# A change to a kernel

A Trainium2 kernel in raw Bass. Each change is traced through the code before it is run; then its result is given, and at the end why.

## The inputs

From the reference program:

~~~python
kernel_name = 'mk_gnn_preln_d1_gnn_r8_358d78'
_drawn_inputs = setup_inputs
def setup_inputs(seed: int=0):
    np.random.seed(seed)
    _w = jnp.asarray
    def _rec_inputs():
        import jax
        import jax.numpy as jnp
        _gk = jax.random.key(seed)
        x = -4.129e-05 + 1 * jax.random.normal(jax.random.fold_in(_gk, 1), (6250, 128), jnp.float32)
        src = jax.random.randint(jax.random.fold_in(_gk, 2), (200000,), 0, 6250, jnp.int32)
        dst = jax.random.randint(jax.random.fold_in(_gk, 3), (200000,), 0, 6250, jnp.int32)
        _o = jnp.argsort(dst, stable=True)
        src = src[_o]
        dst = dst[_o]
        edge_type_16 = jax.random.randint(jax.random.fold_in(_gk, 12), (200000,), 0, 16, jnp.int32)
        return (x, src, dst, edge_type_16)
    x, src, dst, edge_type_16 = _rec_inputs()
    def _L0_gnn_setup():
        import jax, jax.numpy as jnp
        import numpy as np
        N_NODES = 6250
        N_REL = 16
        EMB = 128
        N_BASES = 16
        N_EDGES = 125000
        key = jax.random.key(seed)
        ks = jax.random.split(key, 9)
        src = jax.random.randint(ks[0], (N_EDGES,), 0, N_NODES)
        rel = jax.random.randint(ks[1], (N_EDGES,), 0, N_REL)
        dst = jax.random.randint(ks[2], (N_EDGES,), 0, N_NODES)
        embeddings = jax.random.normal(ks[3], (N_NODES, EMB), dtype=jnp.float32)
        tokeys = jax.random.normal(ks[4], (EMB, EMB), dtype=jnp.float32) / np.sqrt(EMB)
        toqueries = jax.random.normal(ks[5], (EMB, EMB), dtype=jnp.float32) / np.sqrt(EMB)
        relations = jax.random.normal(ks[6], (N_REL, EMB), dtype=jnp.float32)
        comps = jax.random.normal(ks[7], (N_REL, N_BASES), dtype=jnp.float32) / np.sqrt(N_BASES)
        bases_w = jax.random.normal(ks[8], (N_BASES, EMB, EMB), dtype=jnp.float32) / np.sqrt(EMB)
        return {'src': src, 'rel': rel, 'dst': dst, 'embeddings': embeddings, 'tokeys': tokeys, 'toqueries': toqueries, 'relations': relations, 'comps': comps, 'bases_w': bases_w}
    _L0_gnn_all = _L0_gnn_setup()
    _L0_gnn_in = {k: v for k, v in _L0_gnn_all.items() if k in ('tokeys', 'toqueries', 'relations', 'comps', 'bases_w')}
    del _L0_gnn_all
    return {'x': x, 'src': src, 'dst': dst, 'edge_type_16': edge_type_16, 'L0_gnn_tokeys': _L0_gnn_in['tokeys'], 'L0_gnn_toqueries': _L0_gnn_in['toqueries'], 'L0_gnn_relations': _L0_gnn_in['relations'], 'L0_gnn_comps': _L0_gnn_in['comps'], 'L0_gnn_bases_w': _L0_gnn_in['bases_w']}
def setup_inputs(seed=0):
    import zlib
    import numpy as np
    out = dict(_drawn_inputs(seed))
    spreads = {}
    factors = {}
    for name, (base, spread) in spreads.items():
        noise = np.random.default_rng([zlib.crc32(name.encode()), seed]).standard_normal(out[name].shape)
        drawn = base * np.exp(spread * noise) if base else spread * noise
        out[name] = jnp.asarray(drawn.astype(out[name].dtype))
    for name, factor in factors.items():
        out[name] = (out[name] * factor).astype(out[name].dtype)
    return out
~~~

## The kernel

This version passes the check below. Parts that the changes do not touch are left out, as marked.

~~~python
from contextlib import ExitStack
import concourse.bass as bass
from concourse import mybir
from concourse.alu_op_type import AluOpType as ALU
ACT = mybir.ActivationFunctionType
AX = mybir.AxisListType
F32 = mybir.dt.float32
F16 = mybir.dt.float16
BF16 = mybir.dt.bfloat16
I32 = mybir.dt.int32
P = 128
EMB = 128
EPS = 1e-5
def program(nc, x, src, dst, rel, tokeys, toqueries, relations, comps, bases_w, out):
    N = x.shape[0]
    E = src.shape[0]
    R = relations.shape[0]
    NBASE = comps.shape[1]
    assert R == 16 and NBASE == 16 and x.shape[1] == EMB
    NB = -(-N // P)
    LASTN = N - (NB - 1) * P
    EP = 125
    NCOL = E // EP
    TC = 32
    NCH = NCOL // TC
    assert E == EP * NCOL and NCOL == NCH * TC
    WIN = 128
    G = 36
# ... lines 29 to 35 stand in the diff
    SENT = HOLE << 11
    ZROWS = max(N, HOLE + 1) * R + 2 * R
    EK = EP // 16 * 16
    Z = nc.dram_tensor("Z_messages", (ZROWS, EMB), F32, kind="Internal").ap()
    stream = nc.dram_tensor("bucket_streams", (NREC // P, P), F32, kind="Internal").ap()
    with ExitStack() as ctx:
        def sb(name, shape, dt):
            return ctx.enter_context(nc.sbuf_tensor(name, shape, dt))
        def sem(name):
            return ctx.enter_context(nc.semaphore(name))
        bank = [ctx.enter_context(nc.psum_tensor(f"bank{i}", [P, 512], F32)) for i in range(8)]
        arena = sb("arena", [P, 3 * G * EMB], F32)
        Q = P // NBASE
        bases = arena[:, 0:EMB * EMB // Q].rearrange("p (h j) -> p h j", j=EMB)
        Gbuf = [arena[:, p * G * EMB:(p + 1) * G * EMB].rearrange("p (k i) -> p k i", k=G) for p in range(2)]
        OW = arena[:, 2 * G * EMB:3 * G * EMB].rearrange("p (k n) -> p k n", k=G)
        marks = arena[0:NB, 2 * G * EMB:3 * G * EMB]
        stage = sb("stage", [P, 8192], F32)
        raw = [stage[0:EP, k * NCOL:(k + 1) * NCOL].bitcast(I32) for k in range(5)]
# ... lines 55 to 57 left out
        OHN = [stage[:, p * G * 64:(p + 1) * G * 64].bitcast(BF16).rearrange("p (k n) -> p k n", k=G) for p in range(2)]
# ... lines 59 to 70 left out
        gen_br = gen_br_flat.rearrange("p (b r) -> p b r", r=R)
        X = sb("X", [P, NB, EMB], F32)
        stats = sb("stats", [P, NB, 6], F32)
# ... lines 74 to 79 stand in the diff
        lo2 = sb("lo2", [EP, NCOL, 2], F16)
        iotaB = sb("iotaB", [EP, NBP], F16)
        iotaS = sb("iotaS", [EP, WIN], F16)
# ... lines 83 to 87 left out
        before16 = sb("before16", [EP, EP], F16)
        ones16 = sb("ones16", [EP, 1], F16)
        OHB = [sb(f"OHB{p}", [EP, TC, NBP], F16) for p in range(2)]
# ... lines 91 to 97 stand in the diff
        PAY = [pay_all[0:EP, p, :].rearrange("p (t x b) -> p t x b", t=TC, x=2) for p in range(2)]
        late = pay_all[:, :, :].rearrange("p a b -> p (a b)")
        ORT = late[:, 0:G // 2 * P].bitcast(BF16).rearrange("p (k e) -> p k e", e=P)
        BD = late[:, G // 2 * P:G // 2 * P + 2 * P].bitcast(BF16).rearrange("p (t n) -> p t n", t=2)
        own8 = late[:, G // 2 * P + 2 * P:G // 2 * P + 2 * P + 16 * P].bitcast(F32).rearrange("p (t n) -> p t n", t=8)
# ... lines 103 to 109 stand in the diff
        wload = sb("wload", [P, 2, EMB], F32)
        rload = sb("rload", [R, EMB + NBASE], F32)
        KQT = sb("KQT", [P, 2, EMB], F32)
# ... lines 113 to 120 left out
        H = sb("H", [P, EMB], F32)
# ... lines 122 to 131 left out
        RL = [sb(f"RL{p}", [G, P], F32) for p in range(2)]
        RI = sb("RI", [P, G], I32)
        IDX = [sb(f"IDX{p}", [P, G], I32) for p in range(2)]
        NLI = sb("NLI", [P, 2, G], I32)
        NLF = sb("NLF", [P, G], BF16)
        INV = sb("INV", [P, G], F32)
        RRF = sb("RRF", [P, G], BF16)
        OHR = [sb(f"OHR{p}", [P, G, R], BF16) for p in range(2)]
# ... lines 140 to 143 left out
        ORD = sb("ORD", [P, G, 4, R], BF16)
# ... lines 145 to 150 left out
        gen_bucket, gen_bw = small[:, 0:NB], small[:, 64:64 + NB]
        gen_r, gen_we = small[:, 128:128 + R], small[:, 160:161]
        gen_node = PR[0][0:EP, :]
# ... lines 154 to 160 stand in the diff
            pool_go pe_go iota_p
            g_edges g_prep g_mask g_cnt_mm g_counted g_idx g_rows g_turn_mm g_turned g_lk g_own g_msg
            g_sum_mm g_added g_out g_stored""".split()
        s = {n: sem("s_" + n) for n in names}
        zst = [s["zst0"], s["zst1"]]
# ... lines 166 to 171 stand in the diff
            return ap.unsqueeze(1).broadcast_to([ap.shape[0], n, *ap.shape[1:]])
        def pairs(ap):
            return ap.rearrange("p (c two) -> p c two", two=2)
        def over_pairs(ap, n):
            return ap.unsqueeze(2).broadcast_to([ap.shape[0], ap.shape[1], n, 2])
        PT = TC // 4
        PIECES = [(2, 2 * NBP), (1, 0), (7, 0), (0, 0)]
        NCOUNT = bank[2][0:NB, 508:509]
        S2, S4, S8, S16, ALL = 0, 16, 24, 28, 30
# ... lines 181 to 193 left out
        def dyn(i):
            return not isinstance(i, int)
        block = ctx.enter_context(nc.Block())
        @block.sync
        def _(sp):
            ev = lambda a: a.rearrange("(p c) -> p c", p=EP)
# ... lines 200 to 214 stand in the diff
                sp.dma_start(zr, ZS[par][0:n, :]).then_inc(zst[par], 16)
            LOW = (HOLE - 1) // P // 2
            with sp.Fori(0, LOW) as j:
                store_z(j * 2, 0, 0)
                store_z(j * 2 + 1, 1, 0)
            with sp.Fori(LOW, (NB - 1) // 2) as j:
                store_z(j * 2, 0, 2)
                store_z(j * 2 + 1, 1, 2)
            store_z(NB - 1, 0, 2, LASTN)
            sp.wait_ge(s["scat"], NCH * 16)
            sp.wait_ge(s["nt_row"], 1)
            bad = sp.value_load(ROWI[0:1, 3 * NB:3 * NB + 1], min_val=0, max_val=16 * NB)
            with sp.If(bad < 1):
                def bucket(b, par):
                    if dyn(b) or b < NB:
                        if dyn(b) or b >= 2:
                            sp.wait_ge(s["rl_t"], b - 1)
                        sp.dma_start(RL[par][:, :], stream[bass.ds(b * (STRIDE // P), G), :]).then_inc(rl[par], 16)
                    if dyn(b) or b >= 2:
                        store_out(b - 2, par)
                def store_out(b, par, n=P):
                    sp.wait_ge(s["o"], b + 1)
                    sp.dma_start(out[bass.ds(b * P, n), :], O[par][0:n, :]).then_inc(ost[par], 16)
                bucket(0, 0)
                bucket(1, 1)
                with sp.Fori(0, (NB - 1) // 2 - 1) as j:
# ... lines 241 to 244 left out
                store_out(NB - 1, 0, LASTN)
                sp.wait_ge(ost[0], 16 * ((NB + 1) // 2))
                sp.wait_ge(ost[1], 16 * (NB // 2))
            with sp.If(bad > 0):
                sp.wait_ge(zst[0], 16 * ((NB + 1) // 2))
                sp.wait_ge(zst[1], 16 * (NB // 2))
                for k, a in enumerate((src, dst, rel)):
                    sp.dma_start(raw[k], ev(a)).then_inc(s["g_edges"], 16)
                sp.wait_ge(s["g_out"], 1)
                sp.dma_start(out[0:(NB - 1) * P, :].rearrange("(b p) i -> p b i", p=P), X[:, 0:NB - 1, :])\
                    .then_inc(s["g_stored"], 16)
                sp.dma_start(out[(NB - 1) * P:N, :], X[0:LASTN, NB - 1, :]).then_inc(s["g_stored"], 16)
                sp.wait_ge(s["g_stored"], 32)
        @block.gpsimd
        def _(pool):
            g = nc.gpsimd
            g.memset(X[:, NB - 1, :], 0.0)
            g.memset(zrow[:, :], 0.0)
            g.drain().then_inc(s["const"], 1)
            g.iota(iotaB[:], [[1, NBP]], base=0, channel_multiplier=0, allow_small_or_imprecise_dtypes=True)
# ... lines 265 to 267 left out
            g.memset(ident4k[:], 0.0)
            g.memset(ident16[:], 0.0)
# ... lines 270 to 276 stand in the diff
            g.iota(PARI[:, 0:1], [[0, 1]], base=0, channel_multiplier=1)
            g.memset(epsc[:], EPS)
            g.iota(POSI[:], [[0, 1]], base=0, channel_multiplier=STRIDE)
            g.drain().then_inc(s["const"], 1)
            pool.wait_ge(s["const"], 2)
            g.tensor_copy(POS[:, 0:1], POSI[:])
# ... lines 283 to 285 left out
            g.affine_select(out=spread[:], in_=spread[:], compare_op=ALU.not_equal, fill=1.0, base=0,
                            pattern=[[1, NBASE], [0, Q]], channel_multiplier=-1)
            g.affine_select(out=before16[:], in_=before16[:], compare_op=ALU.is_gt, fill=0.0, base=0,
                            pattern=[[1, EP]], channel_multiplier=-1)
            g.affine_select(out=upto16[:], in_=upto16[:], compare_op=ALU.is_ge, fill=0.0, base=0,
# ... lines 291 to 301 stand in the diff
                if dyn(i) or i >= 1:
                    pool.wait_ge(s["scat"], i * 16)
                else:
                    pool.wait_ge(s["marks_st"], 16)
                pool.sem_inc(s["pool_go"], 1)
                g.indirect_dma_start(stream, bass.IndirectOffsetOnAxis(IDXW[par][:, 0:1], 1), REC[par][:], None)\
                    .then_inc(s["scat"], 16)
            def key_query(i, par):
                pool.wait_ge(s["so_sb"], i + 1)
                if dyn(i) or i >= 2:
                    pool.wait_ge(s["rec_mm"], i - 1)
                g.tensor_tensor(PR[par][:], SO[:, 0:P], SO[:, P:2 * P], ALU.mult).then_inc(s["prod"], 1)
# ... lines 314 to 320 stand in the diff
            pool.wait_ge(zst[1], 16 * (NB // 2))
            pool.wait_ge(s["zrow"], 16)
            pool.wait_ge(s["nt_row"], 1)
            bad = pool.value_load(ROWI[0:1, 3 * NB:3 * NB + 1], min_val=0, max_val=16 * NB)
            with pool.If(bad < 1):
                def gather(b, par):
                    n = pool.value_load(ROWI[0:1, bass.ds(b, 1)], min_val=FLOOR, max_val=G)
# ... lines 328 to 330 left out
                    pool.sem_inc(s["pool_go"], 1)
                    def tile(k):
                        g.indirect_dma_start(Gbuf[par][:, k, :], None, Z, bass.IndirectOffsetOnAxis(IDX[par][:, k:k + 1], 0))\
                            .then_inc(gat[par], 16)
                    def tail(k):
                        with pool.If(n > k):
                            tile(k)
                            if k + 1 < G:
# ... lines 339 to 349 left out
            with pool.If(bad > 0):
                with pool.Fori(0, NCOL) as t:
                    pool.wait_ge(s["g_idx"], t + 1)
                    pool.sem_inc(s["pool_go"], 1)
                    g.indirect_dma_start(gen_rows, None, Z, bass.IndirectOffsetOnAxis(gen_idx, 0))\
                        .then_inc(s["g_rows"], 16)
        @block.vector
        def _(dve):
            v = nc.vector
            cnt = {}
            def chain(ins, name):
                cnt[name] = cnt.get(name, 0) + 1
                ins.then_inc(s[name], 1)
# ... lines 363 to 382 stand in the diff
            chain(v.tensor_scalar(qmask[:], iotaN[:, 0:Q], stats[:, 0, 0:1], None, ALU.is_equal), "edge")
# ... lines 384 to 389 stand in the diff
                    dve.wait_ge(s["pf"], i * 4 - 4)
                v.tensor_tensor(OHB[par][:].rearrange("p t (c two) -> p t c two", two=2), over_b(pairs(iotaB[:]), TC),
# ... lines 392 to 407 stand in the diff
                v.bn_aggr(mv[:, b, :], stats[:, b, :]).then_inc(s["varr"], 1)
# ... lines 409 to 439 stand in the diff
                v.tensor_copy(RK2[:], RK16[:].unsqueeze(2).broadcast_to([EP, TC, 2])).then_inc(s["rk"], 1)
                dve.wait_ge(s["rk"], i + 1)
                if dyn(i) or i >= 2:
# ... lines 443 to 475 stand in the diff
            chain(v.tensor_scalar(NT[:, 1:2], NTI[:, 1:2], float(FLOOR), None, ALU.max), "nt")
            chain(v.tensor_scalar(PARI[:, 1:2], PARI[:, 0:1], 1, None, ALU.bitwise_and), "nt")
            chain(v.tensor_tensor(NT[:, 3:4], NT[:, 1:2], PARI[:, 1:2], ALU.mult), "nt")
            chain(v.tensor_tensor(NT[:, 2:3], NT[:, 1:2], NT[:, 3:4], ALU.subtract), "nt")
            chain(v.tensor_scalar(NT[:, 4:5], MX[:], float(WIN), None, ALU.is_gt), "nt")
            chain(v.tensor_scalar(NT[:, 5:6], NT[:, 0:1], float(BCAP), None, ALU.is_ge), "nt")
            chain(v.tensor_tensor(NT[:, 4:5], NT[:, 4:5], NT[:, 5:6], ALU.max), "nt")
# ... lines 483 to 486 left out
            with dve.If(bad < 1):
                def records(b):
# ... lines 489 to 492 left out
                    v.tensor_copy(RI[:], bank[3][:, 0:G]).then_inc(s["ri"], 1)
                def tables(b, par):
                    dve.wait_ge(s["ri"], b + 1)
                    if dyn(b) or b >= 1:
                        dve.wait_ge(s["rrf"], b)
                    v.tensor_scalar(NLI[:, 0, :], RI[:], 127, None, ALU.bitwise_and).then_inc(s["dec"], 1)
                    v.tensor_scalar(NLI[:, 1, :], RI[:], 7, R - 1, ALU.logical_shift_right, ALU.bitwise_and)\
                        .then_inc(s["dec"], 1)
                    v.tensor_scalar(INV[:], RI[:], float(SENT), float(R), ALU.is_equal, ALU.mult).then_inc(s["inv"], 1)
# ... lines 502 to 507 left out
                    v.tensor_tensor(RRF[:], NLI[:, 1, :], INV[:], ALU.add).then_inc(s["rrf"], 1)
# ... lines 509 to 512 left out
                        dve.wait_ge(s["ord"], b - 1)
                    v.tensor_tensor(OHR[par][:], over_b(iotaP[:, 0:R], G), over_t(RRF[:], R), ALU.is_equal)\
                        .then_inc(s["ohr"], 1)
                    v.tensor_tensor(OHN[par], over_b(iotaP, G), over_t(NLF[:], P), ALU.is_equal)\
                        .then_inc(s["ohn"], 1)
                def gather_index(b, par):
                    if dyn(b) or b >= 2:
                        dve.wait_ge(s["acc"], b - 1)
                    v.tensor_scalar(IDX[par][:], RI[:], 7, None, ALU.logical_shift_right).then_inc(s["idx"], 1)
                def own_counts(b):
                    dve.wait_ge(s["cnt"], b + 1)
                    if dyn(b) or b >= 1:
                        dve.wait_ge(s["cx"], b)
                    for h in range(2):
                        v.tensor_tensor(own8[:, 4 * h:4 * h + 4, :], bank[h][:, :].rearrange("p (t n) -> p t n", t=4),
                                        over_t(T8[:, 4 * h:4 * h + 4], P), ALU.mult).then_inc(s["cm"], 1)
# ... lines 529 to 531 left out
                    v.tensor_copy(VR[:], V[:, bass.ds(b, 1), :].broadcast_to([P, 8, R])).then_inc(s["vr"], 1)
                    v.tensor_reduce(CX[:], own8.rearrange("p t n -> p n t"), AX.X, ALU.add).then_inc(s["cx"], 1)
                def weights(b, par):
# ... lines 535 to 540 left out
                    link(v.tensor_tensor(WC[:, 1, :], VT, WC[:, 0, :], ALU.mult), 2)
                    link(v.reciprocal(WC[:, 2, :], WC[:, 1, :]), 3)
                    link(v.tensor_tensor(WC[:, 3, :], VT, WC[:, 2, :], ALU.mult), 4)
                    link(v.tensor_copy(W3[:, 0, :], WC[:, 3, :]), 5)
                    link(v.tensor_tensor(WC[:, 4, :], WC[:, 3, :], W3[:, 0, :], ALU.subtract), 6)
                    link(v.tensor_copy(W3[:, 1, :], WC[:, 4, :]), 7)
                    link(v.tensor_tensor(WC[:, 5, :], WC[:, 4, :], W3[:, 1, :], ALU.subtract), 8)
                    link(v.tensor_scalar(WC[:, 0, :], WC[:, 5, :], X3[:, 2:3], None, ALU.mult), 9)
                    link(v.scalar_tensor_tensor(out=WC[:, 1, :], in0=W3[:, 1, :], scalar=X3[:, 1:2], in1=WC[:, 0, :],
                                                op0=ALU.mult, op1=ALU.add), 10)
                    if dyn(b) or b >= 1:
                        dve.wait_ge(s["lk"], b * 5)
                    for h in range(2):
                        half = slice(64 * h, 64 * h + 64)
                        v.scalar_tensor_tensor(out=BD[half, h, :], in0=W3[half, 0, :], scalar=X3[half, 0:1],
                                               in1=WC[half, 1, :], op0=ALU.mult, op1=ALU.add).then_inc(s["bd"], 1)
                def weighted_onehot(b, par):
                    if dyn(b) or b >= 1:
                        dve.wait_ge(s["acc"], b)
                    for k in range(5):
                        dve.wait_ge(s["lk"], b * 5 + k + 1)
                        for h in range(2 if k < 4 else 1):
                            n = 8 * k + 4 * h
                            v.tensor_tensor(OW[:, n:n + 4, :], OHN[par][:, n:n + 4, :],
                                            bank[LKB[k % 2][h]][:, :].rearrange("p (t n) -> p t n", t=4), ALU.mult)\
                                .then_inc(s["ow"], 1)
                def finish(b, par):
# ... lines 568 to 570 left out
                    v.scalar_tensor_tensor(out=O[par][:], in0=bank[2][:, 0:EMB], scalar=0.0,
                                           in1=X[:, bass.ds(b, 1), :].rearrange("p a i -> p (a i)"), op0=ALU.max, op1=ALU.add)\
                        .then_inc(s["o"], 1)
                def stepb(b, par, o_total):
# ... lines 575 to 584 left out
                    if dyn(b) or b + 1 < NB:
                        gather_index(b + 1, 1 - par)
# ... lines 587 to 595 left out
                v.tensor_reduce(CX[:, 0:R], identt.rearrange("p t r -> p r t"), AX.X, ALU.add).then_inc(s["masks"], 1)
                v.tensor_reduce(T8[:], identt, AX.X, ALU.add).then_inc(s["masks"], 1)
                dve.wait_ge(s["masks"], 2)
                v.tensor_copy(RS[:], over_b(CX[:, 0:R], 8)).then_inc(s["iota_p"], 1)
# ... lines 600 to 607 stand in the diff
                    stepb(j * 2, 0, j * 16 - 16)
                    stepb(j * 2 + 1, 1, j * 16)
                for b in (NB - 1, NB):
                    stepb(b, b % 2, (b // 2 - 1 + b % 2) * 16)
            with dve.If(bad > 0):
                dve.wait_ge(s["marks_st"], 16)
                dve.wait_ge(s["g_edges"], 48)
                chain(v.tensor_scalar(raw[3], raw[0], P - 1, None, ALU.bitwise_and), "g_prep")
                chain(v.tensor_copy(gen_nloc, raw[3]), "g_prep")
                chain(v.tensor_scalar(raw[3], raw[1], 12, 1, ALU.logical_shift_right, ALU.logical_shift_left), "g_prep")
                chain(v.tensor_tensor(raw[4], raw[1], raw[3], ALU.add), "g_prep")
                chain(v.tensor_scalar(raw[4], raw[4], 4, None, ALU.logical_shift_left), "g_prep")
                chain(v.tensor_tensor(raw[3], raw[4], raw[2], ALU.bitwise_or), "g_prep")
                chain(v.tensor_copy(gen_rel, raw[2]), "g_prep")
                chain(v.memset(gen_cnt, 0.0), "g_prep")
                chain(v.memset(gen_acc, 0.0), "g_prep")
                dve.sem_inc(s["g_counted"], 2)
                dve.sem_inc(s["g_added"], 2)
                def masks(t, base):
                    v.tensor_scalar(gen_node, iotaN[0:EP, :], gen_nloc[:, bass.ds(t, 1)], None, ALU.is_equal)\
                        .then_inc(s["g_mask"], 1)
                    v.tensor_tensor(gen_bucket, iotaB[:, 0:NB], q2[:, bass.ds(t, 1), 0].broadcast_to([EP, NB]), ALU.is_equal)\
                        .then_inc(s["g_mask"], 1)
                    v.tensor_scalar(gen_r, iotaN[0:EP, 0:R], gen_rel[:, bass.ds(t, 1)], None, ALU.is_equal)\
                        .then_inc(s["g_mask"], 1)
                    dve.wait_ge(s["g_mask"], base + 3)
                    v.tensor_tensor(gen_br, over_t(gen_bucket, R), over_b(gen_r, NB), ALU.mult).then_inc(s["g_mask"], 1)
                    dve.wait_ge(s["g_mask"], base + 4)
                with dve.Fori(0, NCOL) as t:
                    masks(t, t * 4)
                    dve.wait_ge(s["g_cnt_mm"], t + 1)
                    for k in range(2):
                        v.tensor_tensor(gen_cnt_half[k], gen_cnt_half[k], bank[k][:, 0:HALF], ALU.add)\
# ... lines 641 to 643 left out
                chain(v.tensor_scalar(gen_cnt, gen_cnt, 1.0, None, ALU.max), "g_prep")
                chain(v.tensor_tensor(gen_cnt, gen_cnt, gen_v, ALU.mult), "g_prep")
                chain(v.reciprocal(gen_w, gen_cnt), "g_prep")
                chain(v.tensor_tensor(gen_w, gen_w, gen_v, ALU.mult), "g_prep")
                with dve.Fori(0, NCOL) as t:
                    v.tensor_copy(gen_idx, raw[3][:, bass.ds(t, 1)]).then_inc(s["g_idx"], 1)
                    masks(t, t * 4 + 4 * NCOL)
                    dve.wait_ge(s["g_lk"], t + 1)
                    for k in range(2):
                        v.tensor_tensor(gen_picked[:, k * HALF:(k + 1) * HALF], bank[k][0:EP, 0:HALF],
                                        gen_br_flat[:, k * HALF:(k + 1) * HALF], ALU.mult).then_inc(s["g_own"], 1)
                    dve.wait_ge(s["g_own"], t * 4 + 2)
                    v.tensor_reduce(gen_we, gen_picked, AX.X, ALU.add).then_inc(s["g_own"], 1)
                    dve.wait_ge(s["g_own"], t * 4 + 3)
                    v.tensor_scalar(gen_bw, gen_bucket, gen_we, None, ALU.mult).then_inc(s["g_own"], 1)
                    dve.wait_ge(s["g_own"], t * 4 + 4)
                    dve.wait_ge(s["g_rows"], t * 16 + 16)
                    v.tensor_tensor(gen_msg, over_t(gen_bw, EMB), over_b(gen_rows, NB), ALU.mult).then_inc(s["g_msg"], 1)
                    for k in range(GCH):
# ... lines 663 to 665 left out
                        v.tensor_tensor(part, part, bank[2 + k % 2][:, 0:n], ALU.add).then_inc(s["g_added"], 1)
                    dve.wait_ge(s["g_added"], t * GCH + GCH + 2)
                v.scalar_tensor_tensor(out=X[:].rearrange("p b i -> p (b i)"), in0=gen_acc, scalar=0.0,
                                       in1=X[:].rearrange("p b i -> p (b i)"), op0=ALU.max, op1=ALU.add)\
                    .then_inc(s["g_out"], 1)
        @block.scalar
        def _(act):
            a = nc.scalar
            a.dma_start(wload[:, 0, :], tokeys).then_inc(s["w_in"], 16)
# ... lines 675 to 689 stand in the diff
                    a.copy(WT[:].rearrange("p r (q h) -> p h q r", q=Q)[:, 4 * k + h, :, :],
                           bank[k][:, h * Q * R:(h + 1) * Q * R].rearrange("p (q r) -> p q r", r=R)).then_inc(s["wt_sb"], 1)
# ... lines 692 to 697 stand in the diff
                    act.wait_ge(s["z_mm"], i * 4 - 4)
                a.activation(HT[par][:], bank[6][:, 0:P], ACT.Relu).then_inc(s["ht"], 1)
            def copy_prefix(i, par):
# ... lines 701 to 710 stand in the diff
                        .then_inc(s["pfread"], 1)
            def copy_so(i):
# ... lines 713 to 715 left out
                a.copy(SO[:], bank[6][:, 0:2 * P]).then_inc(s["so_sb"], 1)
            def copy_d(i, par):
# ... lines 718 to 720 left out
                a.copy(DS[par][:], bank[2][:, 0:2 * NBP]).then_inc(s["d_sb"], 1)
            def copy_rec(i, par):
                act.wait_ge(s["rec_mm"], i + 1)
                if dyn(i) or i >= 2:
                    act.wait_ge(s["scat"], i * 16 - 16)
                a.activation(REC[par][:], bank[3][0:NB, 0:WIN], ACT.Copy, bias=BIG * 4097).then_inc(s["rec_sb"], 1)
                if dyn(i) or i < NB:
                    a.activation(V[:, bass.ds(i, 1), :].rearrange("p a r -> p (a r)"), bank[3][:, 256:256 + R],
                                 ACT.Exp, scale=1.0 / EMB).then_inc(s["v"], 1)
                else:
                    a.copy(stats[0:1, 0, 0:1], stats[0:1, 0, 1:2]).then_inc(s["v"], 1)
            def copy_z(i, par):
                for k in range(4):
# ... lines 734 to 736 left out
                    a.copy(ZS[par][:, k * 512:(k + 1) * 512], bank[4 + k % 2][:, :]).then_inc(s["z_sb"], 1)
            tot = {}
            z_total = lambda i: tot["z"]
            def step(i, par, zt):
                tot["z"] = zt
                if dyn(i) or i < NCH:
# ... lines 743 to 745 left out
                if dyn(i) or 1 <= i <= NCH:
                    copy_d(i - 1, 1 - par)
# ... lines 748 to 755 stand in the diff
                step(j * 2, 0, j * 16)
                step(j * 2 + 1, 1, j * 16)
            for i in range(NB - 1, NCH + 2):
# ... lines 759 to 761 left out
            with act.If(bad < 1):
                def spread_relations(b, par):
# ... lines 764 to 766 left out
                    a.copy(ORD[:], OHR[par][:].unsqueeze(2).broadcast_to([P, G, 4, R])).then_inc(s["ord"], 1)
                def bucket(b, par):
# ... lines 769 to 771 left out
                    for k in range(3):
                        n = min(8, G // 2 - 8 * k)
                        a.copy(ORT[:, 8 * k:8 * k + n, :].rearrange("p k e -> p (k e)"),
# ... lines 775 to 784 left out
            with act.If(bad > 0):
                with act.Fori(0, NCOL) as t:
                    act.wait_ge(s["g_turn_mm"], t + 1)
                    a.copy(gen_nodeT, bank[6][:, 0:EP]).then_inc(s["g_turned"], 1)
        @block.tensor
        def _(pe):
            t_ = nc.tensor
            pe.wait_ge(s["const"], 4)
            pe.wait_ge(s["w_in"], 64)
            t_.transpose(bank[4][:, 0:P], wload[:, 0, :], identf[:])
            t_.transpose(bank[4][:, P:2 * P], wload[:, 1, :], identf[:]).then_inc(s["kq_t"], 1)
            t_.transpose(bank[5][:, 0:R], rload[:, 0:EMB], identf[0:R, 0:R])
            t_.transpose(bank[5][0:NBASE, 64:64 + R], rload[:, EMB:EMB + NBASE], identf[0:R, 0:R])\
                .then_inc(s["kq_t"], 1)
            pe.wait_ge(s["kq_sb"], 3)
            pe.wait_ge(s["bases_in"], 16)
            t_.matmul(bank[5][:, 128:128 + R], spread[:].rearrange("p b q -> p (b q)"), compsT[:], start=True, stop=True)\
                .then_inc(s["kq_t"], 1)
            pe.wait_ge(s["comps_d"], 1)
            for h in range(EMB // Q):
                mm = t_.matmul(bank[h // 4][:, (h % 4) * Q * R:(h % 4 + 1) * Q * R], bases[:, h, :],
                               compsD[:].rearrange("p q r -> p (q r)"), start=(h % 4 == 0), stop=True, skip_group_check=True)
                if h % 4 == 3:
                    mm.then_inc(s["wt_mm"], 1)
            pe.wait_ge(s["wt_sb"], 16)
            def prefix(i, par):
                pe.wait_ge(s["tree"], i * 5 + 5)
                if dyn(i) or i >= 1:
                    pe.wait_ge(s["ncount"], i)
                if dyn(i) or i >= 2:
                    pe.wait_ge(s["d_sb"], i - 1)
                t_.matmul(NCOUNT, TREE[par][:, ALL, 0:NB], ones16[:], start=True, stop=True)
                tree, eye = TREE[par], ident16[0:EP, 0:EP]
                for k, (pb, c0) in enumerate(PIECES):
                    if dyn(i) or i >= 1:
                        pe.wait_ge(s["pfread"], i * 4 - 3 + k)
                    o = bank[pb][0:EP, c0:c0 + PT * NBP]
                    t_.matmul(o, before16[:], over_b(tree[:, ALL, :], PT), start=True, stop=False)
                    for node in ((), (S8,), (S16,), (S16, S8 + 2))[k]:
                        t_.matmul(o, eye, over_b(tree[:, node, :], PT), start=False, stop=False)
# ... lines 825 to 832 left out
            def transpose_h(i):
# ... lines 834 to 836 left out
                t_.transpose(bank[6][:, 0:P], H[:], identf[:]).then_inc(s["th"], 1)
            def compact(i, par):
                pe.wait_ge(s["ohs"], i + 1)
                pe.wait_ge(s["pay"], i * 2 + 2)
                if dyn(i) or i >= 1:
                    pe.wait_ge(s["d_sb"], i)
                if dyn(i) or i + 1 < NCH:
                    pe.wait_ge(s["pfread"], i * 4 + 5)
                    pe.wait_ge(s["ncount"], i + 2)
# ... lines 846 to 885 left out
            pe.wait_ge(s["rec_sb"], NCH)
            pe.wait_ge(s["v"], NCH)
# ... lines 888 to 895 left out
            with pe.If(bad < 1):
                def turn_records(b, par, rl_total):
                    pe.wait_ge(rl[par], rl_total)
                    if dyn(b) or b >= 1:
                        pe.wait_ge(s["ri"], b)
                    if dyn(b) or b >= 2:
                        pe.wait_ge(s["w"], b * 10 - 10)
                    pe.sem_inc(s["pe_go"], 1)
                    t_.transpose(bank[3][:, 0:G], RL[par][:], identf[0:G, 0:G]).then_inc(s["rl_t"], 1)
# ... lines 905 to 923 left out
                def sum_counts(b):
                    pe.wait_ge(s["v"], NCH)
                    pe.wait_ge(s["cx"], b + 1)
                    if dyn(b) or b + 1 < NB:
                        pe.wait_ge(s["ri"], b + 2)
# ... lines 929 to 1010 left out
~~~

## The check

Each version is built for the chip and then run in the instruction-level simulator with its race detector on. The run must end, and the outputs must be finite and agree with the reference within bounds. A version can fail by a data race, a semaphore race, a deadlock, NaN or inf, wrong values, a read of memory that it has not written, or a refusal by the build. The simulator fills memory that was never written with NaN and refuses most reads of bytes that still belong to an earlier tile.

## Change 1, to the kernel above

~~~diff
--- before.py
+++ after.py
@@ -29,7 +29,7 @@
     BCAP = G * P
     STRIDE = 2 * BCAP
     FLOOR = 32
-    NREC = NB * STRIDE
+    NREC = NB * STRIDE + -(-E // P) * P + P
     BIG = 2048.0
     NBP = NB + NB % 2
     HOLE = int(2 * BIG) + 1
@@ -74,6 +74,7 @@
         mv = sb("mean_var", [P, NB, 2], F32)
         rstd = sb("rstd", [P, NB], F32)
         std = sb("std", [P, NB], F32)
+        shift = sb("shift", [P, NB], F32)
         epsc = sb("eps_col", [P, 1], F32)
         q2 = sb("q2", [EP, NCOL, 2], F16)
         hi2 = sb("hi2", [EP, NCOL, 2], F16)
@@ -91,7 +92,7 @@
         TREE = [sb(f"TREE{p}", [EP, TC - 1, NBP], F16) for p in range(2)]
         PFS = sb("PFS", [EP, TC, NBP], F16)
         M = sb("M", [EP, TC, NBP], F16)
-        COUNT = [sb(f"COUNT{p}", [NB, 1], F32) for p in range(2)]
+        COUNT = sb("COUNT", [NB, NCH], F32)
         RK16 = sb("RK16", [EP, TC], F16)
         RK2 = sb("RK2", [EP, TC, 2], F16)
         pay_all = sb("pay_all", [P, 2, TC * 2 * NBP], F16)
@@ -103,7 +104,6 @@
         DS = [sb(f"DS{p}", [P, 2 * NBP], F16) for p in range(2)]
         REC = [sb(f"REC{p}", [NB, WIN], F32) for p in range(2)]
         POS = sb("POS", [NB, NCH + 1], F32)
-        LIM = sb("LIM", [NB, 1], F32)
         POSI = sb("POSI", [NB, 1], I32)
         MX = sb("MX", [NB, 1], F32)
         IDXW = [sb(f"IDXW{p}", [NB, 1], I32) for p in range(2)]
@@ -154,7 +154,7 @@
         gen_nodeT = HT[0][:, 0:EP]
         gen_rows = SO[0:EP, 0:EMB]
         gen_idx = RI[0:EP, 0:1]
-        names = """const x_in w_in bases_in edges_in kq_t kq_sb wt_mm wt_sb comps_d edge edges_done
+        names = """const x_in0 x_in1 x_in2 x_in3 x_in4 w_in bases_in edges_in kq_t kq_sb wt_mm wt_sb comps_d edge edges_done
             dup stat varr stdd ln ohb tree pf pfread ncount own fold m_sum rk ohs idxw mx pos pay d_mm d_sb rec_mm rec_sb scat
             h th ht so_mm so_sb prod z_mm z_sb zst0 zst1 zrow v nt nt_mm nt_row marks_sb marks_st
             rl0 rl1 rl_t ri dec nlf idx inv rrf ohn ohr ord vr cnt cm cx cs masks x3 w w3 bd tp oht lk ow gat0 gat1 acc o ost0 ost1
@@ -166,6 +166,8 @@
         rl = [s["rl0"], s["rl1"]]
         gat = [s["gat0"], s["gat1"]]
         ost = [s["ost0"], s["ost1"]]
+        x_in = [s[f"x_in{k}"] for k in range(5)]
+        XB = [(NB - 1) * k // 4 for k in range(5)]
         def over_t(ap, n):
             return ap.unsqueeze(2).broadcast_to([ap.shape[0], ap.shape[1], n])
         def over_b(ap, n):
@@ -200,15 +202,19 @@
             for k, a in enumerate((src, dst, rel)):
                 sp.dma_start(raw[k][0:EK, :], ev(a)[0:EK, :]).then_inc(s["edges_in"], 16)
                 sp.dma_start(raw[k][EK:EP, :], ev(a)[EK:EP, :]).then_inc(s["edges_in"], 16)
-            sp.dma_start(X[:, 0:NB - 1, :], x[0:(NB - 1) * P, :].rearrange("(b p) i -> p b i", p=P))\
-                .then_inc(s["x_in"], 16)
+            for k in range(4):
+                sp.dma_start(X[:, XB[k]:XB[k + 1], :], x[XB[k] * P:XB[k + 1] * P, :].rearrange("(b p) i -> p b i", p=P))\
+                    .then_inc(x_in[k], 16)
+                if k == 0:
+                    sp.dma_start(bases.rearrange("p h j -> p (h j)"), bases_w.rearrange("b (q h) j -> (b q) (h j)", q=Q))\
+                        .then_inc(s["bases_in"], 16)
             sp.wait_ge(s["const"], 1)
             LK = LASTN // 16 * 16
-            sp.dma_start(X[0:LK, NB - 1, :], x[(NB - 1) * P:(NB - 1) * P + LK, :]).then_inc(s["x_in"], 16)
-            sp.dma_start(X[LK:LASTN, NB - 1, :], x[(NB - 1) * P + LK:N, :]).then_inc(s["x_in"], 16)
+            sp.dma_start(X[0:LK, NB - 1, :], x[(NB - 1) * P:(NB - 1) * P + LK, :]).then_inc(x_in[4], 16)
+            sp.dma_start(X[LK:LASTN, NB - 1, :], x[(NB - 1) * P + LK:N, :]).then_inc(x_in[4], 16)
             sp.dma_start(Z[(HOLE - 1) * R:(HOLE + 1) * R, :], zrow[:, :]).then_inc(s["zrow"], 16)
             sp.wait_ge(s["marks_sb"], 1)
-            sp.dma_start(stream.rearrange("(b s) p -> b (s p)", s=STRIDE // P)[:, 0:G * P], marks).then_inc(s["marks_st"], 16)
+            sp.dma_start(stream[0:NB * STRIDE // P, :].rearrange("(b s) p -> b (s p)", s=STRIDE // P)[:, 0:G * P], marks).then_inc(s["marks_st"], 16)
             def store_z(i, par, skip, n=P):
                 sp.wait_ge(s["z_sb"], i * 4 + 4)
                 zr = Z[bass.ds(i * (P * R) + skip * R, n * R), :].rearrange("(p r) i -> p (r i)", r=R)
@@ -270,7 +276,6 @@
             g.memset(identb[:], 0.0)
             g.memset(before16[:], 1.0)
             g.memset(ones16[:], 1.0)
-            g.memset(MX[:], 0.0)
             g.memset(upto16[:], 16.0)
             g.memset(spread[:], 0.0)
             g.iota(QI[:, 0:1], [[0, 1]], base=0, channel_multiplier=1)
@@ -291,11 +296,21 @@
                             pattern=[[1, NB]], channel_multiplier=-1)
             g.drain().then_inc(s["const"], 1)
             pool.wait_ge(s["const"], 3)
-            g.tensor_scalar_add(LIM[:], POS[:, 0:1], float(BCAP)).then_inc(s["const"], 1)
+            pool.sem_inc(s["const"], 1)
             g.memset(marks, float(SENT)).then_inc(s["marks_sb"], 1)
             pool.wait_ge(s["wt_mm"], 4)
             for p in range(2):
                 g.memset(Gbuf[p], 0.0).then_inc(s["marks_sb"], 1)
+            def chunk_counts(i, par):
+                pool.wait_ge(s["ncount"], i + 1)
+                if dyn(i) or i >= 1:
+                    pool.wait_ge(s["pos"], i)
+                g.tensor_tensor(POS[:, bass.ds(i + 1, 1)], POS[:, bass.ds(i, 1)], COUNT[:, bass.ds(i, 1)], ALU.add)\
+                    .then_inc(s["pos"], 1)
+            def window_index(i, par):
+                if dyn(i) or i >= 2:
+                    pool.wait_ge(s["scat"], i * 16 - 16)
+                g.tensor_copy(IDXW[par][:], POS[:, bass.ds(i, 1)]).then_inc(s["idxw"], 1)
             def scatter(i, par):
                 pool.wait_ge(s["rec_sb"], i + 1)
                 pool.wait_ge(s["idxw"], i + 1)
@@ -314,7 +329,10 @@
             def step(i, par):
                 if dyn(i) or 1 <= i <= NB:
                     key_query(i - 1, 1 - par)
+                if dyn(i) or i < NCH:
+                    chunk_counts(i, par)
                 if dyn(i) or 2 <= i:
+                    window_index(i - 2, par)
                     scatter(i - 2, par)
             run_steps(pool, step, NCH + 1)
             pool.wait_ge(zst[0], 16 * ((NB + 1) // 2))
@@ -363,20 +381,15 @@
                 dve.wait_ge(s[name], cnt[name])
             dve.wait_ge(s["edges_in"], 96)
             SRC, DST, REL, A, B = raw
-            chain(v.tensor_scalar(A, SRC, 7, None, ALU.logical_shift_right), "edge")
-            v.tensor_copy(q2[:, :, 0], A).then_inc(s["edges_done"], 1)
+            v.tensor_scalar(A, SRC, 7, None, ALU.logical_shift_right).then_inc(s["edges_done"], 1)
             chain(v.tensor_scalar(B, SRC, P - 1, None, ALU.bitwise_and), "edge")
             chain(v.tensor_scalar(SRC, DST, 1, None, ALU.logical_shift_right), "edge")
-            chain(v.tensor_scalar(SRC, SRC, BIG, None, ALU.subtract), "edge")
-            v.scalar_tensor_tensor(out=hi2[:, :, 0], in0=DST, scalar=2 * BIG, in1=SRC, op0=ALU.is_ge, op1=ALU.add)\
+            v.scalar_tensor_tensor(out=SRC, in0=DST, scalar=2 * BIG, in1=SRC, op0=ALU.is_ge, op1=ALU.add)\
                 .then_inc(s["edges_done"], 1)
             dve.wait_ge(s["edges_done"], 2)
-            chain(v.tensor_scalar(A, REL, 7, None, ALU.logical_shift_left), "edge")
-            chain(v.tensor_tensor(B, A, B, ALU.bitwise_or), "edge")
-            chain(v.tensor_scalar(A, DST, 1, 11, ALU.bitwise_and, ALU.logical_shift_left), "edge")
-            chain(v.tensor_tensor(B, A, B, ALU.bitwise_or), "edge")
-            v.tensor_scalar(lo2[:, :, 0], B, BIG, None, ALU.subtract).then_inc(s["edges_done"], 1)
-            dve.wait_ge(s["edges_done"], 3)
+            chain(v.scalar_tensor_tensor(out=B, in0=REL, scalar=float(P), in1=B, op0=ALU.mult, op1=ALU.add), "edge")
+            chain(v.tensor_scalar(DST, DST, 1, None, ALU.bitwise_and), "edge")
+            v.scalar_tensor_tensor(out=B, in0=DST, scalar=BIG, in1=B, op0=ALU.mult, op1=ALU.add).then_inc(s["edges_done"], 1)
             dve.wait_ge(s["const"], 4)
             chain(v.tensor_scalar(QI[:, 1:2], QI[:, 0:1], Q - 1, None, ALU.bitwise_and), "edge")
             chain(v.tensor_copy(stats[:, 0, 0:1], QI[:, 1:2]), "edge")
@@ -384,6 +397,7 @@
             dve.wait_ge(s["kq_t"], 3)
             chain(v.tensor_copy(compsB[:], bank[5][:, 128:128 + R]), "edge")
             v.tensor_tensor(compsD[:], over_t(qmask[:], R), over_b(compsB[:], Q), ALU.mult).then_inc(s["comps_d"], 1)
+            NODES = ((S2, 16), (S4, 8), (S8, 4), (S16, 2), (ALL, 1))
             def bucket_onehot(i, par):
                 if dyn(i) or i >= 2:
                     dve.wait_ge(s["m_sum"], i - 1)
@@ -392,16 +406,21 @@
                                 over_pairs(q2[:, bass.ds(i * TC, TC), :], NBP // 2), ALU.is_equal).then_inc(s["ohb"], 1)
                 dve.wait_ge(s["ohb"], i + 1)
                 halves = OHB[par][:].rearrange("p (u two) b -> p two u b", two=2)
-                for k, (d0, n) in enumerate(((S2, 16), (S4, 8), (S8, 4), (S16, 2), (ALL, 1))):
-                    v.tensor_tensor(TREE[par][:, d0:d0 + n, :], halves[:, 0, :, :], halves[:, 1, :, :], ALU.add)\
-                        .then_inc(s["tree"], 1)
-                    dve.wait_ge(s["tree"], i * 5 + k + 1)
-                    if n > 1:
-                        halves = TREE[par][:, d0:d0 + n, :].rearrange("p (u two) b -> p two u b", two=2)
-            dve.wait_ge(s["dup"], 1)
+                v.tensor_tensor(TREE[par][:, S2:S2 + 16, :], halves[:, 0, :, :], halves[:, 1, :, :], ALU.add)\
+                    .then_inc(s["tree"], 1)
+            def tree_level(i, par, k):
+                (c0, m), (d0, n) = NODES[k - 1:k + 1]
+                halves = TREE[par][:, c0:c0 + m, :].rearrange("p (u two) b -> p two u b", two=2)
+                dve.wait_ge(s["tree"], i * 5 + k)
+                v.tensor_tensor(TREE[par][:, d0:d0 + n, :], halves[:, 0, :, :], halves[:, 1, :, :], ALU.add)\
+                    .then_inc(s["tree"], 1)
+            dve.wait_ge(s["dup"], 2)
             bucket_onehot(0, 0)
-            dve.wait_ge(s["x_in"], 48)
+            for k in range(1, 5):
+                tree_level(0, 0, k)
             for b in range(NB):
+                if b in XB:
+                    dve.wait_ge(x_in[XB.index(b)], 16 if b < NB - 1 else 32)
                 v.bn_stats(stats[:, b, :], X[:, b, :]).then_inc(s["stat"], 1)
             for b in range(NB):
                 dve.wait_ge(s["stat"], b + 1)
@@ -409,31 +428,27 @@
             dve.wait_ge(s["stdd"], 1)
             v.reciprocal(rstd[:], std[:]).then_inc(s["ln"], 1)
             dve.wait_ge(s["ln"], 1)
-            def payload(i, par):
+            v.scalar_tensor_tensor(out=shift[:], in0=mv[:, :, 0], scalar=-1.0, in1=rstd[:], op0=ALU.mult, op1=ALU.mult)\
+                .then_inc(s["ln"], 1)
+            def payload(i, par, k):
                 if dyn(i) or i >= 2:
                     dve.wait_ge(s["d_mm"], i - 1)
-                for k, half in enumerate((hi2, lo2)):
-                    v.tensor_tensor(PAY[par][:, :, k, :].rearrange("p t (c two) -> p t c two", two=2),
-                                    OHB[par][:].rearrange("p t (c two) -> p t c two", two=2),
-                                    over_pairs(half[:, bass.ds(i * TC, TC), :], NBP // 2), ALU.mult).then_inc(s["pay"], 1)
-            def chunk_counts(i, par):
-                dve.wait_ge(s["ncount"], i + 1)
-                if dyn(i) or i >= 1:
-                    dve.wait_ge(s["mx"], i)
-                    dve.wait_ge(s["pos"], i)
-                v.tensor_tensor(MX[:], COUNT[par][:], MX[:], ALU.max).then_inc(s["mx"], 1)
-                v.scalar_tensor_tensor(out=POS[:, bass.ds(i + 1, 1)], in0=COUNT[par][:], scalar=POS[:, bass.ds(i, 1)],
-                                       in1=LIM[:], op0=ALU.add, op1=ALU.min).then_inc(s["pos"], 1)
-            def ranks(i, par):
+                half = (hi2, lo2)[k]
+                v.tensor_tensor(PAY[par][:, :, k, :].rearrange("p t (c two) -> p t c two", two=2),
+                                OHB[par][:].rearrange("p t (c two) -> p t c two", two=2),
+                                over_pairs(half[:, bass.ds(i * TC, TC), :], NBP // 2), ALU.mult).then_inc(s["pay"], 1)
+            def own_prefix(i, par):
                 dve.wait_ge(s["pfread"], i * 4 + 4)
                 if dyn(i) or i >= 1:
                     dve.wait_ge(s["m_sum"], i)
                 v.tensor_tensor(M[:], PFS[:], OHB[par][:], ALU.mult).then_inc(s["own"], 1)
+            def fold(i):
                 dve.wait_ge(s["own"], i + 1)
+                v.tensor_tensor(M[:, :, 24:48], M[:, :, 0:24], M[:, :, 24:48], ALU.add).then_inc(s["fold"], 1)
+            def ranks(i, par):
+                dve.wait_ge(s["fold"], i + 1)
                 if dyn(i) or i >= 1:
                     dve.wait_ge(s["ohs"], i)
-                v.tensor_tensor(M[:, :, 24:48], M[:, :, 0:24], M[:, :, 24:48], ALU.add).then_inc(s["fold"], 1)
-                dve.wait_ge(s["fold"], i + 1)
                 with nc.allow_low_precision("whole numbers"):
                     v.tensor_reduce(RK16[:], M[:, :, 24:NBP], AX.X, ALU.add).then_inc(s["m_sum"], 1)
                 dve.wait_ge(s["m_sum"], i + 1)
@@ -443,33 +458,29 @@
                     dve.wait_ge(s["d_mm"], i - 1)
                 v.tensor_tensor(OHS[par].rearrange("p t (c two) -> p t c two", two=2), over_b(pairs(iotaS[:]), TC),
                                 over_pairs(RK2[:], WIN // 2), ALU.is_equal).then_inc(s["ohs"], 1)
-            def normalise(i):
-                if dyn(i) or i >= 1:
-                    dve.wait_ge(s["th"], i)
-                v.tensor_scalar(H[:], X[:, bass.ds(i, 1), :].rearrange("p a i -> p (a i)"), mv[:, bass.ds(i, 1), 0],
-                                rstd[:, bass.ds(i, 1)], ALU.subtract, ALU.mult).then_inc(s["h"], 1)
-            def window_index(i, par):
-                if dyn(i) or i >= 2:
-                    dve.wait_ge(s["scat"], i * 16 - 16)
-                v.tensor_copy(IDXW[par][:], POS[:, bass.ds(i, 1)]).then_inc(s["idxw"], 1)
             def step(i, par):
-                if dyn(i) or 2 <= i:
-                    window_index(i - 2, par)
-                if dyn(i) or i < NB:
-                    normalise(i)
+                ahead = dyn(i) or i + 1 < NCH
                 if dyn(i) or i < NCH:
-                    chunk_counts(i, par)
-                if dyn(i) or i + 1 < NCH:
-                    bucket_onehot(i + 1, 1 - par)
-                if dyn(i) or i < NCH:
-                    payload(i, par)
-                if dyn(i) or i < NCH:
+                    if ahead:
+                        bucket_onehot(i + 1, 1 - par)
+                    payload(i, par, 0)
+                    if ahead:
+                        tree_level(i + 1, 1 - par, 1)
+                    payload(i, par, 1)
+                    if ahead:
+                        tree_level(i + 1, 1 - par, 2)
+                    own_prefix(i, par)
+                    if ahead:
+                        tree_level(i + 1, 1 - par, 3)
+                    fold(i)
+                    if ahead:
+                        tree_level(i + 1, 1 - par, 4)
                     ranks(i, par)
-            dve.wait_ge(s["varr"], NB)
-            dve.wait_ge(s["dup"], 3)
+            dve.wait_ge(s["dup"], 6)
             run_steps(dve, step, NCH + 1)
             dve.wait_ge(s["pos"], NCH)
-            dve.wait_ge(s["mx"], NCH)
+            v.tensor_reduce(MX[:], COUNT[:], AX.X, ALU.max).then_inc(s["mx"], 1)
+            dve.wait_ge(s["mx"], 1)
             chain(v.tensor_tensor(NT[:, 0:1], POS[:, NCH:NCH + 1], POS[:, 0:1], ALU.subtract), "nt")
             chain(v.tensor_scalar(NTI[:, 0:1], NT[:, 0:1], float(P - 1), None, ALU.add), "nt")
             chain(v.tensor_scalar(NTI[:, 1:2], NTI[:, 0:1], 7, None, ALU.logical_shift_right), "nt")
@@ -600,8 +611,8 @@
                 v.tensor_tensor(X3[:], T8[:, 0:3], T8[:, 4:7], ALU.add).then_inc(s["iota_p"], 1)
                 dve.wait_ge(s["iota_p"], 4)
                 records(0)
+                gather_index(0, 0)
                 tables(0, 0)
-                gather_index(0, 0)
                 for b in range(2):
                     stepb(b, b, 0)
                 with dve.Fori(1, (NB - 1) // 2) as j:
@@ -675,15 +686,15 @@
             a.dma_start(wload[:, 1, :], toqueries).then_inc(s["w_in"], 16)
             a.dma_start(rload[:, 0:EMB], relations).then_inc(s["w_in"], 16)
             a.dma_start(rload[:, EMB:EMB + NBASE], comps).then_inc(s["w_in"], 16)
-            a.dma_start(bases.rearrange("p h j -> p (h j)"), bases_w.rearrange("b (q h) j -> (b q) (h j)", q=Q)).then_inc(s["bases_in"], 16)
             act.wait_ge(s["kq_t"], 1)
             a.copy(KQT[:].rearrange("p x k -> p (x k)"), bank[4][:, 0:256]).then_inc(s["kq_sb"], 1)
             act.wait_ge(s["kq_t"], 2)
             a.copy(relT[:], bank[5][:, 0:R]).then_inc(s["kq_sb"], 1)
             a.copy(compsT[:], bank[5][0:NBASE, 64:64 + R]).then_inc(s["kq_sb"], 1)
-            for k, half in enumerate((q2, hi2, lo2)):
+            for k, (half, whole, low) in enumerate(((q2, raw[3], 0.0), (hi2, raw[0], -BIG), (lo2, raw[4], -BIG))):
                 act.wait_ge(s["edges_done"], k + 1)
-                a.copy(half[:, :, 1], half[:, :, 0]).then_inc(s["dup"], 1)
+                for c in range(2):
+                    a.activation(half[:, :, c], whole, ACT.Copy, bias=low).then_inc(s["dup"], 1)
             for k in range(4):
                 act.wait_ge(s["wt_mm"], k + 1)
                 for h in range(4):
@@ -692,6 +703,11 @@
             act.wait_ge(s["varr"], NB)
             act.wait_ge(s["const"], 4)
             a.activation(std[:], mv[:, :, 1], ACT.Sqrt, bias=epsc[:, 0:1]).then_inc(s["stdd"], 1)
+            def normalise(i):
+                if dyn(i) or i >= 1:
+                    act.wait_ge(s["th"], i)
+                a.activation(H[:], X[:, bass.ds(i, 1), :].rearrange("p a i -> p (a i)"), ACT.Identity,
+                             bias=shift[:, bass.ds(i, 1)], scale=rstd[:, bass.ds(i, 1)]).then_inc(s["h"], 1)
             def relu_ht(i, par):
                 act.wait_ge(s["th"], i + 1)
                 if dyn(i) or i >= 2:
@@ -701,10 +717,7 @@
                 for k, (pb, c0) in enumerate(PIECES):
                     act.wait_ge(s["pf"], i * 4 + k + 1)
                     if k == 0:
-                        if dyn(i) or i >= 2:
-                            act.wait_ge(s["mx"], i - 1)
-                            act.wait_ge(s["pos"], i - 1)
-                        a.copy(COUNT[par][:], NCOUNT).then_inc(s["ncount"], 1)
+                        a.copy(COUNT[:, bass.ds(i, 1)], NCOUNT).then_inc(s["ncount"], 1)
                         if dyn(i) or i >= 1:
                             act.wait_ge(s["own"], i)
                     a.copy(PFS[:, PT * k:PT * k + PT, :].rearrange("p t b -> p (t b)"), bank[pb][0:EP, c0:c0 + PT * NBP])\
@@ -748,8 +761,12 @@
                 if dyn(i) or i < NB:
                     copy_so(i)
                     copy_z(i, par)
+                if dyn(i) or i + 1 < NB:
+                    normalise(i + 1)
                 if dyn(i) or 2 <= i:
                     copy_rec(i - 2, par)
+            act.wait_ge(s["ln"], 2)
+            normalise(0)
             for i in range(4):
                 step(i, i % 2, (i // 2) * 16)
             with act.Fori(2, (NB - 1) // 2) as j:
~~~

### Trace

1. Hunks in order.
 - `NREC` grows; `shift` is new; `COUNT` becomes one `[NB, NCH]` buffer; `LIM` goes.
 - `x_in` becomes five semaphores, with split points `XB`.
 - SP: X loads in four pieces plus the tail; the `bases` load moves here from ACT; the marks store is sliced.
 - Pool: `MX` memset goes; fourth `const` increment becomes a `sem_inc`; `chunk_counts` and `window_index` arrive (`POS`, `IDXW`, `pos`, `idxw`).
 - DVE: edge packing stays in int32; tree levels are interleaved; `normalise` goes; `fold` is split out; `MX` is one reduce at the end.
 - DVE second phase: `gather_index(0, 0)` now precedes `tables(0, 0)`.
 - ACT: writes both halves of `q2/hi2/lo2`, gains `normalise`, and loses the `mx`/`pos` waits in `copy_prefix`.

2. Constants: N=6250, NB=49, LASTN=106, E=200000, EP=125, NCOL=1600, TC=32, NCH=50, NBP=50, STRIDE=9216. `NREC` is 451584+200064+128 = 651776, or 5092 rows of 128. Without the `LIM` clamp, can a scatter leave `stream`? The worst position is 48*9216+200000 plus a 128 window, which is 642496 and below 651776. In bounds. The marks slice has 3528 rows, 49*72, so its rearrange divides. Reads at `b * 72` with G=36 rows end at 3492, all within the marked area.

3. X loads. XB = [0,12,24,36,48]. The `bn_stats` loop waits for 16 on `x_in[0..3]` at b=0,12,24,36 and for 32 on `x_in[4]` at b=48. The two tail DMAs share `x_in[4]`, and only their full sum 32 is awaited. Rows 106 to 127 of the last block come from the Pool memset, which `sp.wait_ge(s["const"], 1)` puts before the tail DMAs. This holds. `bases_in` is still awaited by PE at 16, from a single DMA.

4. Edge packing. A = SRC>>7 carries `edges_done` 1. B = SRC&127 is chained. SRC = DST>>1 then overwrites what A's instruction read: is that write-after-read open? B's awaited completion follows A's on VectorE, whose queue the Trainium skill's PSUM page calls strict FIFO. The new `scalar_tensor_tensor` makes SRC = (DST>=4096)+(DST>>1), at most 3125; ACT adds -2048, giving -2048..1077, exact in F16. B = REL*128+B, then DST&1, then DST*2048+B, at most 4095; minus 2048 this is at most 2047. The values equal the old packing. DST is overwritten only after `wait_ge(s["edges_done"], 2)`, so its last reader has finished.

5. ACT copies: for k=0,1,2 it waits for `edges_done` 1,2,3, then makes two `Copy` activations from raw[3], raw[0], raw[4]; `dup` reaches 6. Copy with an immediate bias is a form the REC line also uses. DVE waits for `dup` 2 before `bucket_onehot(0, 0)` (reads `q2` only) and 6 before `run_steps`. No printed DVE write reaches raw[0], raw[3] or raw[4] between; if `OHS` aliases `stage` (its definition is left out), the wait on 6 covers that too.

6. Normalisation. `shift` reads `mv` and `rstd`. `mv` is finished because `stdd` follows ACT's `wait_ge(s["varr"], NB)`; `rstd` by `wait_ge(s["ln"], 1)`. ACT waits for `ln` 2 before `normalise(0)`. H reuse: `normalise(i+1)` waits for `th` i+1. For i=0 it needs transpose 0; for i=47 it makes H for block 48; at i=48 the guard `i + 1 < NB` is false. All 49 blocks get one H. PE's step order is left out, so a cycle through `h` cannot be fully excluded, though nothing printed forms one.

7. Trees. `bucket_onehot(i)` makes `tree` 5i+1; levels k=1..4 wait for 5i+k and leave 5i+5, what `prefix(i)` awaits. Chunk 0 does all levels ahead of the loop; in step i the four levels of chunk i+1 run, ending at i=48 with chunk 49. Can `own_prefix(i)` block them? It needs `pfread` 4i+4, hence `prefix(i)`, whose tree was finished in step i-1. No cycle there. `fold(i)` awaits `own` i+1, `ranks(i)` awaits `fold` i+1, and the next M write awaits `m_sum` i.

8. Pool counts. `chunk_counts(i)` awaits `ncount` i+1 and `pos` i, then writes POS column i+1. For i=49 it writes column 50 of 51. `window_index(i-2)` in step i reads column i-2: for i=2 column 0, drained before `const` 3; for i=51 column 49, known by the earlier wait `pos` 49. Reuse of `IDXW[par]` awaits `scat` i*16-16, covering scatter i-2. `scatter` awaits `idxw` i+1. With `COUNT` per chunk, no column is rewritten, so the dropped ACT waits have nothing left to protect. The final reduce of `COUNT` follows `pos` 50, hence `ncount` 50; its 50 columns are all written. `MX` is written there before its first read, and `mx` 1 is awaited.

9. The second phase. `records(0)` ends with `v.tensor_copy(RI[:], bank[3][:, 0:G]).then_inc(s["ri"], 1)`. The next call is now `gather_index(0, 0)`. Its only wait stands under `if dyn(b) or b >= 2:`, and b is 0, so it issues immediately `v.tensor_scalar(IDX[par][:], RI[:], 7, None, ALU.logical_shift_right)`. Does anything await `ri` 1 between write and read? The wait `dve.wait_ge(s["ri"], b + 1)` is the first line of `tables`, which now comes afterwards. In the old order it ran first and covered the index too.

10. Could same-engine order cover it? The vector-engine page of the Trainium skill says the drain between two DVE ops does not make a read-after-write safe, having measured stale data with no semaphore between consecutive ops. FIFO order served step 4 because an awaited completion stood between; here a read directly follows the write of the same RI bytes. No other instruction or wait lies between the calls. The preceding `dve.wait_ge(s["iota_p"], 4)` is issued before `records(0)`.

11. Is the path reached? Buckets average about 4082 records against BCAP 4608, and a chunk of 4000 edges sorted by `dst` shuffles `src` at random, about 82 per bucket against WIN 128. `bad` is therefore expected to be 0 and the `dve.If(bad < 1)` branch runs. Later `gather_index(b + 1, ...)` calls sit in `stepb`, partly left out; they are unchanged.

12. Weighing: arithmetic, bounds and the moved producers hold on the printed lines; the hidden PE order is a minor doubt. The unordered read of RI by `gather_index(0, 0)` occurs on every schedule, as the write and read are neighbours with no wait. The forecast is a data race on `RI`, reported at the start of the bucket phase.

Verdict before the run: it fails with a data race (chance of passing: 5 in 100).

### Result

The version failed with a data race.

~~~text
RaceCondition: Single-core race (core 0)
READ(RI) without proper synchronization with prior op WRITE(RI) which is DVE instruction #781, but this READ is only synchronized with DVE instructions through #780.
Prior Instruction I-1716 : DVE TensorCopy wait:S[s_rl_t]>=1 out=[dt.int32@RI_set:[[36, 128], [1, 36]]] in=[dt.float32@bank3_set:[[512, 128], [1, 36]]]  update:S[s_ri]++1
Current Instruction I-1717 : DVE TensorScalarPtr out=[dt.int32@IDX0_set:[[36, 128], [1, 36]]] in=[dt.int32@RI_set:[[36, 128], [1, 36]], 7] op0=AluOpType.logical_shift_right reverse0=False op1=AluOpType.bypass reverse1=False apply_transpose=False is_tensor_scalar_addr=False is_scalar_tensor_tensor=False is_tensor_tensor_scan=False negate_second_output=False  update:S[s_idx]++1
~~~

## Trying a fix

Steps 9 and 10 found this fault. I-1716, awaiting `s_rl_t`, is the `RI` copy of `records(0)`, DVE #781; I-1717 is `gather_index(0, 0)` reading `RI` into `IDX0`, synchronized only through #780. The repair can put the `ri` wait of `tables(0, 0)` before that read; restoring the two calls' order supplies it.

~~~diff
--- before.py
+++ after.py
@@ -612,6 +612,6 @@
                 dve.wait_ge(s["iota_p"], 4)
                 records(0)
+                tables(0, 0)
                 gather_index(0, 0)
-                tables(0, 0)
                 for b in range(2):
                     stepb(b, b, 0)
~~~

With `tables(0, 0)` first, its `dve.wait_ge(s["ri"], b + 1)` waits for count 1 before `gather_index(0, 0)` reads `RI`. This is the order of the version that passed, so no semaphore count or buffer changes. The remaining risk is a second fault that this race hid: one in the later bucket phase, or in left-out lines that the moved producers touch. The message lies past the reworked first phase, which is likely clean. Chance of passing: 90 in 100.

The patched version passed the check.

The run confirms that the fault is gone and that no second one lay behind it under the check; the patched version was not run on a chip. The patch cures the fault. It gives up one part of the change, computing bucket 0's indices ahead of `tables(0, 0)`, and keeps the rest. The printed lines show no other place to mend.

## Why change 1 failed

The deciding rule is the Trainium skill's, on its vector-engine page: consecutive DVE ops without a semaphore do not make a same-engine read-after-write safe.

A chip could be harmed: a stale RI would give wrong row indices for the gather. This pair on a chip is not run.

The trace in hindsight. Steps 9 and 10 decided it, and they hold.

Step 7 has one index wrong: the M write that follows `ranks(i)` is `own_prefix(i + 1)`, which awaits `m_sum` i+1, not i. The recounted numbers hold: 651776 elements in 5092 rows, a worst end of 642496, `tree` 5i+5, 4000 edges a chunk.

Step 6 left PE's order open, and step 8's last trip, i=51, rests on `run_steps`, which is not printed. The patched version passes with both unchanged, so the check finds no fault there. Step 11's expectation that the `bad < 1` branch runs agrees with the message coming from it.

To carry over. When two calls on VectorE are swapped, check whether the one now first relied on a wait that stands inside the other; a read-after-write on that engine needs a wait or an explicit drain between the write and the read.
